# A change to a kernel

A Trainium2 kernel in Tile for eight cores. Each change is traced through the code before it is run; then its result is given, and at the end why.

## The inputs

From the reference program:

~~~python
kernel_name = 'mk_sandwich_d2_jaxref_r8_ad774d'
~~~

The reference program's inputs, by name, type and shape, before any split over the cores:

~~~text
L0_attn_hidden_states: bfloat16 [8, 256, 256]
L0_attn_w_qkv: bfloat16 [256, 768]
L0_attn_b_qkv: bfloat16 [768]
L0_attn_w_proj: bfloat16 [256, 256]
L0_attn_b_proj: bfloat16 [256]
L0_ffn_router_w: bfloat16 [256, 64]
L0_ffn_router_bias: bfloat16 [64]
L0_ffn_wg: bfloat16 [64, 256, 64]
L0_ffn_wu: bfloat16 [64, 256, 64]
L0_ffn_wd: bfloat16 [64, 64, 256]
L0_ffn_swg: bfloat16 [2, 256, 256]
L0_ffn_swu: bfloat16 [2, 256, 256]
L0_ffn_swd: bfloat16 [2, 256, 256]
L1_attn_W_in: bfloat16 [9248, 256]
L1_attn_conv_w: bfloat16 [512, 1, 4]
L1_attn_conv_b: bfloat16 [512]
L1_attn_A_log: bfloat16 [32]
L1_attn_D_param: bfloat16 [512]
L1_attn_dt_bias: bfloat16 [32]
L1_attn_W_out: bfloat16 [256, 512]
L1_ffn_W0: bfloat16 [1024, 256]
L1_ffn_bias0: bfloat16 [1024]
L1_ffn_W1: bfloat16 [256, 1024]
L1_ffn_bias1: bfloat16 [256]
~~~

## The kernel

This version passes the check below.

~~~python
import math
import numpy as np
import ml_dtypes
from concourse import mybir
import concourse.bass as bass
BF = mybir.dt.bfloat16
F32 = mybir.dt.float32
ACTF = mybir.ActivationFunctionType
ALU = mybir.AluOpType
AX = mybir.AxisListType
def input_shard_spec():
    return {"L0_attn_hidden_states": (("core_a", "core_b", "hbm"), None, None)}
def _consts():
    bf = ml_dtypes.bfloat16
    ident = np.eye(128, dtype=np.float32)
    q = np.arange(128)
    mask = np.where(q[None, :] <= q[:, None], 0.0, -1.0e30).astype(np.float32)
    rows = np.zeros((2, 1280), np.float32)
    rows[0, 0:256] = 1.0
    rows[1, 0:256] = np.arange(256)
    slopes = np.float32([2.0 ** (-0.5 * (i + 1)) for i in range(16)])
    for h in range(16):
        r = slopes[h]
        for s in range(3):
            v = np.float32(np.asarray(r, bf))
            rows[0, 256 + 32 * h + 17 + s] = v
            r = np.float32(r - v)
            rows[1, 768 + 32 * h + 17 + s] = 1.0
        rows[0, 768 + 32 * h + 16] = 1.0
    eh = np.zeros((128, 32), np.float32)
    for s in range(3):
        for h in range(32):
            eh[(0, 64, 96)[s] + h, h] = 1.0
    big = np.concatenate([ident, mask, eh], axis=1).astype(bf)
    rows = rows.astype(bf)
    tri = (q[:, None] <= q[None, :]).astype(np.float32)
    tri2 = (q[:, None] > q[None, :]).astype(np.float32)
    return big, rows, np.concatenate([tri, tri2], axis=1).astype(np.float32)
def kernel(tc, ins, outs):
    nc = tc.nc
    out = outs[0]
    PE, V, A, G = nc.tensor, nc.vector, nc.scalar, nc.gpsimd
    cb_np, row_np, tri_np = _consts()
    row_d = nc.inline_tensor(row_np, name="kconst_row")
    cb_d = nc.inline_tensor(cb_np, name="kconst_bf")
    tri_d = nc.inline_tensor(tri_np, name="kconst_f32")
    def bcast(ap1d, n):
        return bass.AP(tensor=ap1d.tensor, offset=ap1d.offset, ap=[[0, 128], [1, n]])
    from contextlib import ExitStack
    with ExitStack() as es:
        wp = es.enter_context(tc.tile_pool(name="wp", bufs=1))
        sp = es.enter_context(tc.tile_pool(name="sp", bufs=2))
        sm = es.enter_context(tc.tile_pool(name="sm", bufs=2))
        rot = es.enter_context(tc.tile_pool(name="rot", bufs=4))
        pw = es.enter_context(tc.tile_pool(name="pw", bufs=4, space=bass.MemoryType.PSUM))
        pp = es.enter_context(tc.tile_pool(name="pp", bufs=1, space=bass.MemoryType.PSUM))
        pa = es.enter_context(tc.tile_pool(name="pa", bufs=2, space=bass.MemoryType.PSUM))
        def wk(dt=F32):
            return pw.tile([128, 512 if dt == F32 else 1024], dt, name="wk", tag="wk")
        def pk(t, dt=F32):
            return pp.tile([128, 512 if dt == F32 else 1024], dt, name=f"pk{t}", tag=f"pk{t}")
        def acc():
            return pa.tile([128, 512], F32, name="acc", tag="acc")
        x_in = ins["L0_attn_hidden_states"]
        cst = wp.tile([128, 288], BF, name="cst")
        rowc = wp.tile([128, 1280], BF, name="rowc")
        bA = wp.tile([128, 1024], BF, name="bA")
        wqkv = wp.tile([128, 2, 768], BF, name="wqkv")
        va = wp.tile([128, 2, 16, 17], BF, name="va")
        mhalf = wp.tile([128, 1], F32, name="mhalf")
        bB = wp.tile([128, 1824], BF, name="bB")
        zer = wp.tile([128, 272], BF, name="zer")
        wqp = wp.tile([128, 2, 16, 32], BF, name="wqp", tag="at_wqp")
        wkp = wp.tile([128, 2, 16, 32], BF, name="wkp", tag="at_wkp")
        npads = [wp.tile([128, 512], BF, name=f"npad{t}") for t in range(2)]
        xball = wp.tile([128, 2, 256], BF, name="xball")
        xb = [xball[:, t, :] for t in range(2)]
        nc.sync.dma_start(out=xball[:], in_=x_in[0].rearrange("(t p) n -> p t n", t=2))
        nc.sync.dma_start(out=wqkv[:], in_=ins["L0_attn_w_qkv"].rearrange("(k p) n -> p k n", k=2))
        G.memset(mhalf[:], -0.5)
        G.memset(rowc[:], 0.0)
        V.memset(wkp[:], 0.0)
        V.memset(bA[:], 0.0)
        V.memset(wqp[:], 0.0)
        A.dma_start(out=cst[:], in_=cb_d[:, :])
        nc.sync.dma_start(out=rowc[0:2, :], in_=row_d[:, :])
        nc.sync.dma_start(out=bA[0:1, 0:768], in_=ins["L0_attn_b_qkv"].rearrange("(o n) -> o n", o=1))
        nc.sync.dma_start(out=bA[0:1, 768:1024], in_=ins["L0_attn_b_proj"].rearrange("(o n) -> o n", o=1))
        A.preload_act_table_set("exp_and_others")
        V.memset(zer[:], 0.0)
        G.memset(bB[:], 0.0)
        ident, mask, eh = cst[:, 0:128], cst[:, 128:256], cst[:, 256:288]
        posrow, browq, browk = rowc[:, 0:256], rowc[:, 256:768], rowc[:, 768:1280]
        onesrow = rowc[:, 0:128]
        wproj = wp.tile([128, 2, 256], BF, name="wproj")
        nc.sync.dma_start(out=wproj[:], in_=ins["L0_attn_w_proj"].rearrange("(k p) n -> p k n", k=2))
        rw = wp.tile([128, 2, 64], BF, name="rw")
        nc.sync.dma_start(out=rw[:], in_=ins["L0_ffn_router_w"].rearrange("(p k) n -> p k n", k=2))
        rbias = wp.tile([128, 64], BF, name="rbias")
        nc.sync.dma_start(out=rbias[:], in_=bcast(ins["L0_ffn_router_bias"][:], 64))
        alog = wp.tile([128, 32], BF, name="alog")
        nc.sync.dma_start(out=alog[:], in_=bcast(ins["L1_attn_A_log"][:], 32))
        Win = ins["L1_attn_W_in"]
        cw = wp.tile([128, 512, 4], BF, name="cw")
        wvT = wp.tile([128, 2, 512], BF, name="wvT")
        nc.sync.dma_start(out=cw[:].rearrange("p a b -> p (a b)"), in_=bcast(ins["L1_attn_conv_w"][:, :, :].flatten(), 2048))
        nc.sync.dma_start_transpose(out=wvT[:], in_=Win[0:512, :])
        swg = wp.tile([128, 2, 2, 256], BF, name="swg")
        nc.sync.dma_start(out=swg[:], in_=ins["L0_ffn_swg"].rearrange("s (p k) f -> p s k f", k=2))
        swu = wp.tile([128, 2, 2, 256], BF, name="swu")
        nc.sync.dma_start(out=swu[:], in_=ins["L0_ffn_swu"].rearrange("s (p k) f -> p s k f", k=2))
        swd = wp.tile([128, 4, 256], BF, name="swd")
        nc.sync.dma_start(out=swd[:], in_=ins["L0_ffn_swd"].rearrange("s (m p) d -> p (s m) d", p=128))
        NCH = 8
        NTANH = 4
        wg, wu, wd = [], [], []
        for c in range(NCH):
            a = wp.tile([128, 8, 2, 64], BF, name=f"wg{c}")
            nc.sync.dma_start(out=a[:], in_=ins["L0_ffn_wg"][8 * c:8 * c + 8].rearrange("e (p k) f -> p e k f", k=2))
            b = wp.tile([128, 8, 2, 64], BF, name=f"wu{c}")
            nc.sync.dma_start(out=b[:], in_=ins["L0_ffn_wu"][8 * c:8 * c + 8].rearrange("e (p k) f -> p e k f", k=2))
            d = wp.tile([128, 4, 256], BF, name=f"wd{c}")
            nc.sync.dma_start(out=d[:], in_=ins["L0_ffn_wd"][8 * c:8 * c + 8].rearrange("(m e) f d -> (e f) m d", e=2))
            wg.append(a)
            wu.append(b)
            wd.append(d)
        tri = wp.tile([128, 256], F32, name="tri")
        nc.sync.dma_start(out=tri[:], in_=tri_d[:, :])
        Dbc = wp.tile([128, 512], BF, name="Dbc")
        nc.sync.dma_start(out=Dbc[:], in_=bcast(ins["L1_attn_D_param"][:], 512))
        for nm, o, n in (("L1_attn_conv_b", 0, 512), ("L1_attn_dt_bias", 512, 32), ("L1_ffn_bias0", 544, 1024), ("L1_ffn_bias1", 1568, 256)):
            nc.sync.dma_start(out=bB[0:1, o:o + n], in_=ins[nm].rearrange("(o n) -> o n", o=1))
        wgtT = wp.tile([128, 2, 512], BF, name="wgtT")
        nc.sync.dma_start_transpose(out=wgtT[:], in_=Win[512:1024, :])
        wdtT = wp.tile([128, 2, 32], BF, name="wdtT")
        nc.sync.dma_start_transpose(out=wdtT[:], in_=Win[9216:9248, :])
        wBT, wCT = [], []
        for c in range(4):
            a = wp.tile([128, 2, 1024], BF, name=f"wBT{c}", tag=f"wBTt{c}")
            nc.sync.dma_start_transpose(out=a[:], in_=Win[1024 + 1024 * c:2048 + 1024 * c, :])
            b = wp.tile([128, 2, 1024], BF, name=f"wCT{c}")
            nc.sync.dma_start_transpose(out=b[:], in_=Win[5120 + 1024 * c:6144 + 1024 * c, :])
            wBT.append(a)
            wCT.append(b)
        woT = wp.tile([128, 4, 256], BF, name="woT")
        nc.sync.dma_start_transpose(out=woT[:], in_=ins["L1_attn_W_out"][:, :])
        w0T = []
        w1T = []
        for k in range(2):
            a = wp.tile([128, 1, 1024], BF, name=f"w0T{k}")
            nc.sync.dma_start_transpose(out=a[:], in_=ins["L1_ffn_W0"][:, 128 * k:128 * k + 128])
            w0T.append(a[:, 0, :])
            a = wp.tile([128, 4, 256], BF, name=f"w1T{k}")
            nc.sync.dma_start_transpose(out=a[:], in_=ins["L1_ffn_W1"][:, 512 * k:512 * k + 512])
            w1T.append(a)
        qT = wp.tile([128, 4, 256], BF, name="qT", tag="at_qT")
        kT = wp.tile([128, 4, 256], BF, name="kT", tag="at_kT")
        def rstd(mv):
            rs = sm.tile([128, 1], F32, name="rs", tag="rs", bufs=4)
            ve = sm.tile([128, 1], F32, name="ve", tag="ve", bufs=4)
            V.tensor_scalar(ve[:], mv[:, 1:2], 1e-5, None, op0=ALU.add)
            G.tensor_tensor(rs[:], ve[:], mhalf[:], op=ALU.pow)
            return rs
        def stats(src):
            st = sm.tile([128, 6], F32, name="st", tag="st", bufs=4)
            V.bn_stats(out=st[:], in_=src)
            mv = sm.tile([128, 2], F32, name="mv", tag="mv", bufs=4)
            V.bn_aggr(out=mv[:], in_=st[:])
            return mv, rstd(mv)
        def norm(src, dst):
            mv, rs = stats(src)
            V.tensor_scalar(dst, src, mv[:, 0:1], rs[:], op0=ALU.subtract, op1=ALU.mult)
        def post(y, xold, name):
            mv, rs = stats(y)
            tmp = sp.tile([128, 256], F32, name="lnt", tag="lnt")
            V.tensor_scalar(tmp[:], y, mv[:, 0:1], None, op0=ALU.subtract)
            xn = sp.tile([128, 256], F32, name=name, tag="x2" if name == "x2" else "x13")
            V.scalar_tensor_tensor(xn[:], tmp[:], rs[:], xold, op0=ALU.mult, op1=ALU.add)
            return xn
        def transT(t, src_aps, dst, eng, ps=None):
            ps = pk(t, BF) if ps is None else ps
            n = len(src_aps)
            for i, s in enumerate(src_aps):
                PE.transpose(ps[:, 128 * i:128 * i + 128], s, ident)
            o = ps[:, 0:128 * n].rearrange("p (k n) -> p k n", k=n)
            if eng is A:
                A.copy(dst, o)
            else:
                V.tensor_copy(dst, o)
        def v4(ps):
            return ps[:].rearrange("p (a b) -> p a b", a=4)
        wj = wp.tile([128, 4, 2, 512], BF, name="wj")
        aexp = wp.tile([128, 32], F32, name="aexp")
        def attn(t):
            T = slice(128 * t, 128 * t + 128)
            def banks(diag, lhs, rhs):
                bks = [wk() for _ in range(4)]
                if diag:
                    for i in range(4):
                        PE.matmul(v4(bks[i]), lhs, rhs.rearrange("p (o n) -> p o n", o=1).broadcast_to([128, 4, 128]), start=True, stop=True)
                return bks
            if t == 0:
                b1 = banks(True, ident, mask)
            xn = sp.tile([128, 256], BF, name="xn1", tag="xn", bufs=3)
            mv, rs = stats(xb[t])
            yield
            V.tensor_scalar(xn[:], xb[t], mv[:, 0:1], rs[:], op0=ALU.subtract, op1=ALU.mult)
            xT = sp.tile([128, 2, 128], BF, name="x1T", tag="xT", bufs=4)
            transT(t, [xn[:, 0:128], xn[:, 128:256]], xT[:], V)
            yield
            def vproj():
                ps = pk(1 - t)
                for k in range(2):
                    PE.matmul(ps[:, 0:256], xT[:, k, :], wqkv[:, k, 512:768], start=(k == 0), stop=False)
                PE.matmul(ps[:, 0:256], onesrow, bA[:, 512:768], start=False, stop=True)
                A.copy(va[:, t, :, 0:16], ps[:, 0:256].rearrange("p (h d) -> p h d", h=16))
            for (w, br, dst) in ((wkp, browk, kT), (wqp, browq, qT)):
                ps = pk(0 if w is wkp else 1)
                for m in range(4):
                    o = ps[:, 128 * m:128 * m + 128]
                    for k in range(2):
                        PE.matmul(o, w[:, k, 4 * m:4 * m + 4, :], xT[:, k, :], start=(k == 0), stop=False)
                    PE.matmul(o, br[:, 128 * m:128 * m + 128], posrow[:, T], start=False, stop=True)
                A.copy(dst[:, :, T], v4(ps))
                if t == 1 and w is wqp:
                    vproj()
                yield
            mx = []
            for kt in range(t + 1):
                K = slice(128 * kt, 128 * kt + 128)
                nm = sm.tile([128, 4, 4], F32, name="nm", tag="nm")
                for i in range(4):
                    if t == 0:
                        bk = b1[i]
                    else:
                        bk = pk(i % 2)
                        if kt == t:
                            PE.matmul(v4(bk), ident, mask.rearrange("p (o n) -> p o n", o=1).broadcast_to([128, 4, 128]), start=True, stop=True)
                    for m in range(4):
                        R = slice(32 * i, 32 * i + 32)
                        PE.matmul(bk[:, 128 * m:128 * m + 128], qT[R, m, T], kT[R, m, K], start=(kt != t), stop=True, skip_group_check=True)
                    V.tensor_reduce(nm[:, :, i], v4(bk), axis=AX.X, op=ALU.max, negate=True)
                    if t == 1:
                        yield
                mx.append(nm)
            if t == 0:
                yield
                vproj()
            npad = npads[t]
            dst = npad[:].rearrange("p (a b) -> p a b", a=16)[:, :, 16]
            if t == 0:
                V.tensor_copy(dst, mx[0][:].rearrange("p a b -> p (a b)"))
            else:
                V.tensor_tensor(dst, mx[0][:].rearrange("p a b -> p (a b)"), mx[1][:].rearrange("p a b -> p (a b)"), op=ALU.min)
            yield
            ps = wk(BF) if t == 0 else pk(0, BF)
            for m in range(4):
                PE.transpose(ps[:, 128 * m:128 * m + 128], npad[:, 128 * m:128 * m + 128], ident)
            q2 = sp.tile([128, 4, 128], BF, name="q2", tag="w1k", bufs=4)
            V.tensor_tensor(q2[:], qT[:, :, T], ps[:, 0:512].rearrange("p (a b) -> p a b", a=4), op=ALU.add)
            yield
            av = acc()
            PE.matmul(av[:, 0:272], ident, zer[:], start=True, stop=True, skip_group_check=True)
            n = 4 * (t + 1)
            ps_ = {}
            for idx in range(n + 3):
                if idx < n:
                    kt, i = idx // 4, idx % 4
                    K = slice(128 * kt, 128 * kt + 128)
                    bk = wk()
                    if kt == t:
                        PE.matmul(v4(bk), mask, ident.rearrange("p (o n) -> p o n", o=1).broadcast_to([128, 4, 128]), start=True, stop=True)
                    for m in range(4):
                        R = slice(32 * i, 32 * i + 32)
                        PE.matmul(bk[:, 128 * m:128 * m + 128], kT[R, m, K], q2[R, m, :], start=(kt != t), stop=True, skip_group_check=True)
                    p = rot.tile([128, 4, 128], BF, name="P", tag="P", bufs=5)
                    A.activation(p[:], v4(bk), ACTF.Exp)
                    ps_[idx] = p
                if idx >= 3:
                    kt, i = (idx - 3) // 4, (idx - 3) % 4
                    p = ps_.pop(idx - 3)
                    for m in range(4):
                        h = 4 * m + i
                        PE.matmul(av[:, 17 * h:17 * h + 17], p[:, m, :], va[:, kt, h, :], start=False, stop=True, skip_group_check=True)
                if t == 1 and idx in (3, 7):
                    yield
            yield
            av3 = av[:, 0:272].rearrange("p (h d) -> p h d", h=16)
            ri = sm.tile([128, 16], F32, name="ri", tag="ri")
            V.reciprocal(ri[:], av3[:, :, 16])
            at = sp.tile([128, 256], BF, name="at", tag="at")
            V.tensor_tensor(at[:].rearrange("p (h d) -> p h d", h=16), av3[:, :, 0:16], ri[:].rearrange("p (h o) -> p h o", o=1).broadcast_to([128, 16, 16]), op=ALU.mult)
            yield
            aT = sp.tile([128, 2, 128], BF, name="aT", tag="xT", bufs=4)
            transT(t, [at[:, 0:128], at[:, 128:256]], aT[:], V, wk(BF) if t == 0 else pk(1, BF))
            yield
            y = wk() if t == 0 else pk(1)
            for k in range(2):
                PE.matmul(y[:, 0:256], aT[:, k, :], wproj[:, k, :], start=(k == 0), stop=False)
            PE.matmul(y[:, 0:256], onesrow, bA[:, 768:1024], start=False, stop=True)
            mv, rs = stats(y[:, 0:256])
            tmp = sp.tile([128, 256], F32, name="lnt", tag="lnt")
            V.tensor_scalar(tmp[:], y[:, 0:256], mv[:, 0:1], None, op0=ALU.subtract)
            yield
            xn = sp.tile([128, 256], F32, name="x1", tag="x13")
            V.scalar_tensor_tensor(xn[:], tmp[:], rs[:], xb[t], op0=ALU.mult, op1=ALU.add)
            X1[t] = xn
            yield
        def moe(t):
            x1 = X1[t]
            xn = sp.tile([128, 256], BF, name="xn2", tag="xn", bufs=3)
            norm(x1[:], xn[:])
            xn_k = xn[:].rearrange("p (n k) -> p k n", k=2)
            xT = sp.tile([128, 2, 128], BF, name="x2T", tag="xT", bufs=4)
            transT(t, [xn_k[:, 0, :], xn_k[:, 1, :]], xT[:], V)
            yield
            lg = pk(t)
            for k in range(2):
                PE.matmul(lg[:, 0:64], xT[:, k, :], rw[:, k, :], start=(k == 0), stop=(k == 1))
            sel = sm.tile([128, 64], F32, name="sel", tag="sel")
            V.tensor_tensor(sel[:], lg[:, 0:64], rbias[:], op=ALU.add)
            m8 = sm.tile([128, 8], F32, name="m8", tag="m8")
            V.max(m8[:], sel[:])
            nmx = sm.tile([128, 1], F32, name="nmx", tag="nmx")
            V.tensor_reduce(nmx[:], lg[:, 0:64], axis=AX.X, op=ALU.max, negate=True)
            ee = sm.tile([128, 64], F32, name="ee", tag="ee")
            A.activation(ee[:], lg[:, 0:64], ACTF.Exp, bias=nmx[:])
            em = sm.tile([128, 64], F32, name="em", tag="em")
            ssum = sm.tile([128, 1], F32, name="ssum", tag="ssum")
            V.scalar_tensor_tensor(em[:], sel[:], m8[:, 3:4], ee[:], op0=ALU.is_ge, op1=ALU.mult, accum_out=ssum[:])
            rsum = sm.tile([128, 1], F32, name="rsum", tag="rsum")
            V.reciprocal(rsum[:], ssum[:])
            cmb = sm.tile([128, 64], F32, name="cmb", tag="cmb")
            V.tensor_scalar(cmb[:], em[:], rsum[:], None, op0=ALU.mult)
            yield
            y = acc()
            order = [NCH] + list(range(NCH))
            hs = {}
            for ci in range(NCH + 2):
                if ci <= NCH:
                    c = order[ci]
                    g, u = wk(), wk()
                    for (ps, w, sw) in ((g, wg, swg), (u, wu, swu)):
                        for k in range(2):
                            rhs = w[c][:, :, k, :] if c < NCH else sw[:, :, k, :]
                            PE.matmul(ps[:], xT[:, k, :], rhs, start=(k == 0), stop=(k == 1))
                    sg = rot.tile([128, 512], BF, name="sg", tag="ra0")
                    gu = rot.tile([128, 512], BF, name="gu", tag="rb")
                    if t == 0 and ci < NTANH:
                        th = rot.tile([128, 512], F32, name="th", tag="th", bufs=1)
                        A.activation(th[:], g[:], ACTF.Tanh, scale=0.5)
                        V.scalar_tensor_tensor(sg[:], th[:], 1.0, g[:], op0=ALU.add, op1=ALU.mult)
                        V.scalar_tensor_tensor(gu[:], sg[:], 0.5, u[:], op0=ALU.mult, op1=ALU.mult)
                    else:
                        A.activation(sg[:], g[:], ACTF.Silu)
                        V.tensor_tensor(gu[:], sg[:], u[:], op=ALU.mult)
                    if c < NCH:
                        h = rot.tile([128, 512], BF, name="h", tag="rc")
                        G.tensor_tensor(h[:].rearrange("p (e f) -> p e f", e=8), gu[:].rearrange("p (e f) -> p e f", e=8), cmb[:, 8 * c:8 * c + 8].rearrange("p (e o) -> p e o", o=1).broadcast_to([128, 8, 64]), op=ALU.mult)
                    else:
                        h = gu
                    hs[ci] = h
                if ci > 0:
                    c = order[ci - 1]
                    h = hs.pop(ci - 1)
                    hT = rot.tile([128, 4, 128], BF, name="hT", tag="P", bufs=5)
                    transT(t, [h[:, 128 * j:128 * j + 128] for j in range(4)], hT[:], A if ci % 2 else V, wk(BF) if t == 0 and ci < NTANH else None)
                    for j in range(4):
                        rhs = wd[c][:, j, :] if c < NCH else swd[:, j, :]
                        PE.matmul(y[:, 0:256], hT[:, j, :], rhs, start=(ci == 1 and j == 0), stop=(ci == NCH + 1 and j == 3))
                yield
            X2[t] = post(y[:, 0:256], x1[:], "x2")
            yield
        x3T = wp.tile([128, 2, 259], BF, name="x3T")
        BT0 = [wp.tile([128, 8, 128], BF, name=f"BT0_{i}", tag=f"at_{n}") for i, n in enumerate(("wqp", "wkp", "qT", "kT"))]
        mst = {}
        c3s = [wp.tile([128, 128], BF, name=f"c3_{t}") for t in range(2)]
        def mamba(t):
            x2 = X2[t]
            xn = sp.tile([128, 256], BF, name="xn3", tag="xn", bufs=3)
            norm(x2[:], xn[:])
            o0 = 3 + 128 * t
            transT(t, [xn[:, 0:128], xn[:, 128:256]], x3T[:, :, o0:o0 + 128], V)
            xt = [x3T[:, k, o0:o0 + 128] for k in range(2)]
            yield
            dps = pk(t)
            for k in range(2):
                PE.matmul(dps[:, 0:32], xt[k], wdtT[:, k, :], start=(k == 0), stop=False)
            PE.matmul(dps[:, 0:32], onesrow, bB[:, 512:544], start=False, stop=True)
            z = sm.tile([128, 32], F32, name="z", tag="z")
            V.tensor_copy(z[:], dps[:, 0:32])
            vps = pk(t)
            for j in range(4):
                for k in range(2):
                    PE.matmul(vps[:], x3T[:, k, 128 * t + j:128 * t + j + 128], wj[:, j, k, :], start=(j == 0 and k == 0), stop=False)
            PE.matmul(vps[:], onesrow, bB[:, 0:512], start=False, stop=True)
            yield
            gps = wk()
            for k in range(2):
                PE.matmul(gps[:], xt[k], wgtT[:, k, :], start=(k == 0), stop=(k == 1))
            val = sp.tile([128, 512], BF, name="val", tag="val")
            gate = sp.tile([128, 512], BF, name="gate", tag="gate")
            for (ps, dst) in ((vps, val), (gps, gate)):
                if t == 0:
                    A.activation(dst[:], ps[:], ACTF.Silu)
                else:
                    xm = rot.tile([128, 512], F32, name="xm", tag="th", bufs=1)
                    V.tensor_scalar(xm[:], ps[:], -80.0, None, op0=ALU.max)
                    A.activation(xm[:], xm[:], ACTF.Exp, scale=-1.0)
                    A.activation(xm[:], xm[:], ACTF.Ln, bias=1.0)
                    A.activation(xm[:], xm[:], ACTF.Exp, scale=-1.0)
                    V.tensor_tensor(dst[:], ps[:], xm[:], op=ALU.mult)
            ab = sm.tile([128, 32], F32, name="ab", tag="ab")
            A.activation(ab[:], z[:], ACTF.Abs)
            yield
            stt = {}
            def proj(g):
                c, o = g // 2, 512 * (g % 2)
                bp, cp = wk(), wk()
                for (ps, w) in ((bp, wBT), (cp, wCT)):
                    for j in range(4):
                        for k in range(2):
                            PE.matmul(ps[:, 128 * j:128 * j + 128], w[c][:, k, o + 128 * j:o + 128 * j + 128], xt[k], start=(k == 0), stop=(k == 1))
                if t == 0:
                    BT = BT0[g // 2][:, 4 * (g % 2):4 * (g % 2) + 4, :]
                else:
                    BT = rot.tile([128, 4, 128], BF, name="BT", tag="BT", bufs=3)[:]
                A.copy(BT, v4(bp))
                CT = rot.tile([128, 4, 128], BF, name="CT", tag=f"ra{t}", bufs=4 - t)
                A.copy(CT[:], v4(cp))
                stt[g] = (BT, CT)
            if t == 0:
                A.preload_act_table_set("natural_log_exp_and_others")
            e1 = sm.tile([128, 32], F32, name="e1", tag="e1")
            A.activation(e1[:], ab[:], ACTF.Exp, scale=-1.0)
            proj(0)
            l1 = sm.tile([128, 32], F32, name="l1", tag="l1")
            A.activation(l1[:], e1[:], ACTF.Ln, bias=1.0)
            dt = sm.tile([128, 32], F32, name="dt", tag="dt")
            V.scalar_tensor_tensor(dt[:], z[:], 0.0, l1[:], op0=ALU.max, op1=ALU.add)
            ld = sm.tile([128, 4, 32], F32, name="ld", tag="ld")
            V.scalar_tensor_tensor(ld[:], dt[:].rearrange("p (o h) -> p o h", o=1).broadcast_to([128, 4, 32]), -1.0, aexp[:].rearrange("p (o h) -> p o h", o=1).broadcast_to([128, 4, 32]), op0=ALU.mult, op1=ALU.mult)
            cps = pk(t)
            PE.matmul(cps[:, 128:256], ld[:].rearrange("p a h -> p (a h)"), tri[:, 0:128], start=True, stop=True)
            PE.matmul(cps[:, 0:32], tri[:, 0:128], ld[:, 0, :], start=True, stop=True)
            PE.matmul(cps[:, 32:64], tri[:, 128:256], ld[:, 0, :], start=True, stop=True)
            c3 = c3s[t]
            V.tensor_copy(c3[:], cps[:, 128:256])
            r1 = sm.tile([128, 128], F32, name="r1", tag="r1", bufs=1)
            V.tensor_tensor(r1[64:128, :], cps[64:128, 128:256], c3[64:128, :], op=ALU.subtract)
            cum = sm.tile([128, 64], F32, name="cum", tag="cum")
            V.tensor_copy(cum[:], cps[:, 0:64])
            V.tensor_copy(c3[64:128, :], r1[64:128, :])
            V.tensor_tensor(c3[96:128, :], r1[96:128, :], c3[96:128, :], op=ALU.subtract)
            yield
            cms = {}
            def cmask(g):
                cm = rot.tile([128, 4, 128], F32, name="cm", tag="cm", bufs=2)
                G.affine_select(cm[:], cum[:, 4 * g:4 * g + 4].rearrange("p (h o) -> p h o", o=1).broadcast_to([128, 4, 128]), [[0, 4], [1, 128]], ALU.is_ge, 1.0e30, base=0, channel_multiplier=-1)
                cms[g] = cm
            if t == 0:
                cmask(0)
            proj(1)
            dv = sp.tile([128, 512], BF, name="dv", tag="w1k", bufs=4)
            G.tensor_tensor(dv[:], val[:], Dbc[:], op=ALU.mult)
            if t == 0:
                cmask(1)
                es0 = sm.tile([128, 32], F32, name="es0", tag="es0")
                A.activation(es0[:], cum[:, 32:64], ACTF.Exp)
                vs = wp.tile([128, 512], BF, name="vs")
                V.tensor_tensor(vs[:].rearrange("p (h d) -> p h d", h=32), val[:].rearrange("p (h d) -> p h d", h=32), es0[:].rearrange("p (h o) -> p h o", o=1).broadcast_to([128, 32, 16]), op=ALU.mult)
                mst["vs"] = vs
            else:
                ec = sm.tile([128, 32], F32, name="ec", tag="ec")
                A.activation(ec[:], cum[:, 0:32], ACTF.Exp)
            yield
            if t == 1:
                cmask(0)
                cmask(1)
            Y = acc()
            PE.matmul(Y[:], ident, dv[:], start=True, stop=True, skip_group_check=True)
            if t == 1:
                Yo = acc()
                PE.matmul(Yo[:], ident, zer[:, 0:1].broadcast_to([128, 512]), start=True, stop=True, skip_group_check=True)
            Ls = {}
            yTs = []
            def half(q):
                C = slice(256 * q, 256 * q + 256)
                yg = sp.tile([128, 256], BF, name="yg", tag="yg")
                if t == 0:
                    V.tensor_tensor(yg[:], Y[:, C], gate[:, C], op=ALU.mult)
                else:
                    y1 = sp.tile([128, 256], F32, name="y1", tag="y1", bufs=1)
                    V.tensor_tensor(y1[:].rearrange("p (h d) -> p h d", h=16), Yo[:, C].rearrange("p (h d) -> p h d", h=16), ec[:, 16 * q:16 * q + 16].rearrange("p (h o) -> p h o", o=1).broadcast_to([128, 16, 16]), op=ALU.mult)
                    y2 = sp.tile([128, 256], F32, name="y2", tag="y2", bufs=1)
                    V.tensor_tensor(y2[:], Y[:, C], y1[:], op=ALU.add)
                    V.tensor_tensor(yg[:], y2[:], gate[:, C], op=ALU.mult)
                yT = sp.tile([128, 2, 128], BF, name="yT", tag="yT", bufs=4)
                transT(t, [yg[:, 0:128], yg[:, 128:256]], yT[:], V, wk(BF))
                yTs.append(yT)
            for gi in range(9):
                if gi < 8:
                    g = gi
                    db = pk(t)
                    for j in range(4):
                        h = 4 * g + j
                        PE.matmul(db[:, 128 * j:128 * j + 128], eh[:, h:h + 1].broadcast_to([128, 128]), c3[:], start=True, stop=True)
                    df = rot.tile([128, 4, 128], F32, name="df", tag="df", bufs=2)
                    V.tensor_tensor(df[:], v4(db), cms.pop(g)[:], op=ALU.subtract)
                    if g + 2 < 8:
                        cmask(g + 2)
                    L = rot.tile([128, 4, 128], BF, name="L", tag="rb")
                    A.activation(L[:], df[:], ACTF.Exp)
                    Ls[g] = L
                if gi > 0:
                    g = gi - 1
                    BT, CT = stt.pop(g)
                    L = Ls.pop(g)
                    cbp = wk()
                    for j in range(4):
                        PE.matmul(cbp[:, 128 * j:128 * j + 128], BT[:, j, :], CT[:, j, :], start=True, stop=True)
                    M = rot.tile([128, 4, 128], BF, name="M", tag="P", bufs=5)
                    V.tensor_tensor(M[:], v4(cbp), L[:], op=ALU.mult)
                    if t == 1:
                        cop = wk()
                        for j in range(4):
                            PE.matmul(cop[:, 128 * j:128 * j + 128], BT0[g // 2][:, 4 * (g % 2) + j, :], CT[:, j, :], start=True, stop=True)
                        Mo = rot.tile([128, 4, 128], BF, name="Mo", tag="rc")
                        if g % 2 == 1:
                            A.copy(Mo[:], v4(cop))
                        else:
                            V.tensor_copy(Mo[:], v4(cop))
                    for j in range(4):
                        h = 4 * g + j
                        PE.matmul(Y[:, 16 * h:16 * h + 16], M[:, j, :], val[:, 16 * h:16 * h + 16], start=False, stop=True, skip_group_check=True)
                    if t == 1:
                        for j in range(4):
                            h = 4 * g + j
                            PE.matmul(Yo[:, 16 * h:16 * h + 16], Mo[:, j, :], mst["vs"][:, 16 * h:16 * h + 16], start=False, stop=True, skip_group_check=True)
                if gi + 2 < 8:
                    proj(gi + 2)
                if gi in (6, 8):
                    half(gi // 2 - 3)
                yield
            yo = pk(t)
            for i in range(4):
                PE.matmul(yo[:, 0:256], yTs[i // 2][:, i % 2, :], woT[:, i, :], start=(i == 0), stop=(i == 3))
            X3[t] = post(yo[:, 0:256], x2[:], "x3")
            yield
        every = [wp.tile([128, 8, 256], BF, name=f"every{t}", tag=f"wBTt{t}") for t in range(2)]
        mine = wp.tile([128, 2, 256], BF, name="mine")
        def ffn(t):
            x3 = X3[t]
            xn = sp.tile([128, 256], BF, name="xn4", tag="xn", bufs=3)
            norm(x3[:], xn[:])
            xT = sp.tile([128, 2, 128], BF, name="x4T", tag="xT", bufs=4)
            transT(t, [xn[:, 0:128], xn[:, 128:256]], xT[:], V)
            hT = []
            yield
            for g in range(2):
                ps = wk()
                for j in range(4):
                    n = 4 * g + j
                    o = ps[:, 128 * j:128 * j + 128]
                    for k in range(2):
                        PE.matmul(o, w0T[k][:, 128 * n:128 * n + 128], xT[:, k, :], start=(k == 0), stop=False)
                    PE.matmul(o, bB[:, 544 + 128 * n:544 + 128 * n + 128], onesrow, start=False, stop=True)
                hh = rot.tile([128, 4, 128], BF, name="hT", tag="P", bufs=5)
                A.activation(hh[:], v4(ps), ACTF.Gelu)
                hT.append(hh)
            y = pk(t)
            for n in range(8):
                PE.matmul(y[:, 0:256], hT[n // 4][:, n % 4, :], w1T[n // 4][:, n % 4, :], start=(n == 0), stop=False)
            PE.matmul(y[:, 0:256], onesrow, bB[:, 1568:1824], start=False, stop=True)
            mv, rs = stats(y[:, 0:256])
            tmp = sp.tile([128, 256], F32, name="lnt", tag="lnt")
            V.tensor_scalar(tmp[:], y[:, 0:256], mv[:, 0:1], None, op0=ALU.subtract)
            V.scalar_tensor_tensor(mine[:, t, :], tmp[:], rs[:], x3[:], op0=ALU.mult, op1=ALU.add)
            yield
        X1, X2, X3 = {}, {}, {}
        def run(g, n=1000):
            for _ in range(n):
                if next(g, "end") == "end":
                    return
        gens = {"a": [attn(0), attn(1)], "m": [moe(0), moe(1)], "s": [mamba(0), mamba(1)], "f": [ffn(0), ffn(1)]}
        def go(spec):
            for w in spec.split():
                run(gens[w[0]]["AB".index(w[1])], int(w[2:] or 1))
        ET = mybir.EngineType
        with tc.manual_schedule(engines={ET.Activation, ET.Pool, ET.DVE}):
            go("aA1 aB1 aA1")
            for k in range(2):
                V.tensor_copy(wkp[:, k, :, 0:16], wqkv[:, k, 256:512].rearrange("p (h d) -> p h d", h=16))
                A.mul(wqp[:, k, :, 0:16], wqkv[:, k, 0:256].rearrange("p (h d) -> p h d", h=16), 1.0 / 16.0)
            V.tensor_copy(browk[0:1].rearrange("p (h c) -> p h c", h=16)[:, :, 0:16], bA[0:1, 256:512].rearrange("p (h d) -> p h d", h=16))
            A.mul(browq[0:1].rearrange("p (h c) -> p h c", h=16)[:, :, 0:16], bA[0:1, 0:256].rearrange("p (h d) -> p h d", h=16), 1.0 / 16.0)
            G.memset(va[:], 1.0)
            for t in range(2):
                G.memset(npads[t][:], 0.0)
            G.memset(x3T[:, :, 0:3], 0.0)
            A.activation(aexp[:], alog[:], ACTF.Exp)
            go("aB1 aA2 aB1")
            for j in range(4):
                for k in range(2):
                    G.tensor_tensor(wj[:, j, k, :], wvT[:, k, :], cw[:, :, j], op=ALU.mult)
        with tc.manual_schedule(engines={ET.Activation, ET.Pool, ET.DVE, ET.PE}):
            go("aA1 aB1 aA1 aB1 aA1 aB1 aA1 aB4 aA1 aB1 aA1 aB2 aA1 aB1 aA1 aB1 mA1 aB2")
        with tc.manual_schedule(engines={ET.Activation, ET.DVE}):
            go("mA1 aB1 mA1 aB1 mA1 aB2 mB1 mA1 mB1 mA1 mB1 mA1")
        with tc.manual_schedule(engines={ET.Activation}):
            go("mB1 mA1 mB1 mA1 mB1 mA1 mB1 mA1 mB1 mA2 sA1 mB1 sA1 mB1 sA1")
            go("mB3 sA1")
        go("mB9 sA1 sB1 sA1 sB1 sA2 sB1 sA1 sB1 sA1 sB1 sA4 sB1 sA1 sB2 fA1 sB4")
        with tc.manual_schedule(engines={ET.Activation}):
            go("sB3 fA9 fB9")
        with tc.collective(replica_groups=[list(range(8))], shared_outs=[every[0][:], every[1][:]], sems=2) as cc:
            s0, s1 = cc.sems
            for t, s in ((0, s0), (1, s1)):
                cc.remote_dma_broadcast_einops(every[t][:], mine[:, t], remote_sem=s, repeat="R p f -> S p R f")
            for t, s in ((0, s0), (1, s1)):
                cc.wait_inc(s, 16, acquire=[every[t][:]])
        for t in range(2):
            nc.sync.dma_start(out=out[:, 128 * t:128 * t + 128, :].rearrange("r p f -> p r f"), in_=every[t][:])
~~~

## The check

Each version is built for the chip and then run in the instruction-level simulator with its race detector on. The run must end, and the outputs must be finite and agree with the reference within bounds. A version can fail by a data race, a semaphore race, a deadlock, NaN or inf, wrong values, a read of memory that it has not written, or a refusal by the build. The simulator fills memory that was never written with NaN and refuses most reads of bytes that still belong to an earlier tile. Tile gives a tile its slot at its first write; tiles of one tag take their slots in the order in which the code first writes them, while other ready work may be reordered; a deadlock over slots is found when the kernel is built.

## Change 1, to the kernel above

~~~diff
--- before.py
+++ after.py
@@ -112,7 +112,7 @@
         swd = wp.tile([128, 4, 256], BF, name="swd")
         nc.sync.dma_start(out=swd[:], in_=ins["L0_ffn_swd"].rearrange("s (m p) d -> p (s m) d", p=128))
         NCH = 8
-        NTANH = 4
+        NTANH = 3
         wg, wu, wd = [], [], []
         for c in range(NCH):
             a = wp.tile([128, 8, 2, 64], BF, name=f"wg{c}")
@@ -226,26 +226,42 @@
                     vproj()
                 yield
             mx = []
-            for kt in range(t + 1):
+            blocks = [(kt, i) for kt in range(t + 1) for i in range(4)]
+            bks = {}
+            def score(n):
+                kt, i = blocks[n]
                 K = slice(128 * kt, 128 * kt + 128)
-                nm = sm.tile([128, 4, 4], F32, name="nm", tag="nm")
-                for i in range(4):
-                    if t == 0:
-                        bk = b1[i]
-                    else:
-                        bk = pk(i % 2)
-                        if kt == t:
-                            PE.matmul(v4(bk), ident, mask.rearrange("p (o n) -> p o n", o=1).broadcast_to([128, 4, 128]), start=True, stop=True)
-                    for m in range(4):
-                        R = slice(32 * i, 32 * i + 32)
-                        PE.matmul(bk[:, 128 * m:128 * m + 128], qT[R, m, T], kT[R, m, K], start=(kt != t), stop=True, skip_group_check=True)
-                    V.tensor_reduce(nm[:, :, i], v4(bk), axis=AX.X, op=ALU.max, negate=True)
-                    if t == 1:
-                        yield
-                mx.append(nm)
+                if t == 0:
+                    bk = b1[i]
+                else:
+                    bk = pk(i % 2)
+                    if kt == t:
+                        PE.matmul(v4(bk), ident, mask.rearrange("p (o n) -> p o n", o=1).broadcast_to([128, 4, 128]), start=True, stop=True)
+                for m in range(4):
+                    R = slice(32 * i, 32 * i + 32)
+                    PE.matmul(bk[:, 128 * m:128 * m + 128], qT[R, m, T], kT[R, m, K], start=(kt != t), stop=True, skip_group_check=True)
+                bks[n] = bk
+            def reduce(n):
+                kt, i = blocks[n]
+                if i == 0:
+                    mx.append(sm.tile([128, 4, 4], F32, name="nm", tag="nm"))
+                V.tensor_reduce(mx[kt][:, :, i], v4(bks.pop(n)), axis=AX.X, op=ALU.max, negate=True)
             if t == 0:
+                for n in range(4):
+                    score(n)
+                    reduce(n)
                 yield
                 vproj()
+                yield
+                b2 = banks(True, mask, ident)
+            else:
+                score(0)
+                yield
+                for n in range(8):
+                    if n < 7:
+                        score(n + 1)
+                    reduce(n)
+                    yield
             npad = npads[t]
             dst = npad[:].rearrange("p (a b) -> p a b", a=16)[:, :, 16]
             if t == 0:
@@ -253,7 +269,7 @@
             else:
                 V.tensor_tensor(dst, mx[0][:].rearrange("p a b -> p (a b)"), mx[1][:].rearrange("p a b -> p (a b)"), op=ALU.min)
             yield
-            ps = wk(BF) if t == 0 else pk(0, BF)
+            ps = pa.tile([128, 1024], BF, name="npT", tag="acc") if t == 0 else pk(0, BF)
             for m in range(4):
                 PE.transpose(ps[:, 128 * m:128 * m + 128], npad[:, 128 * m:128 * m + 128], ident)
             q2 = sp.tile([128, 4, 128], BF, name="q2", tag="w1k", bufs=4)
@@ -261,28 +277,29 @@
             yield
             av = acc()
             PE.matmul(av[:, 0:272], ident, zer[:], start=True, stop=True, skip_group_check=True)
-            n = 4 * (t + 1)
+            blocks2 = [(kt, i) for kt in range(t, -1, -1) for i in range(4)]
+            n = len(blocks2)
             ps_ = {}
-            for idx in range(n + 3):
+            for idx in range(n + 4):
                 if idx < n:
-                    kt, i = idx // 4, idx % 4
+                    kt, i = blocks2[idx]
                     K = slice(128 * kt, 128 * kt + 128)
-                    bk = wk()
-                    if kt == t:
-                        PE.matmul(v4(bk), mask, ident.rearrange("p (o n) -> p o n", o=1).broadcast_to([128, 4, 128]), start=True, stop=True)
+                    bk = b2[i] if t == 0 else wk()
                     for m in range(4):
                         R = slice(32 * i, 32 * i + 32)
-                        PE.matmul(bk[:, 128 * m:128 * m + 128], kT[R, m, K], q2[R, m, :], start=(kt != t), stop=True, skip_group_check=True)
+                        PE.matmul(bk[:, 128 * m:128 * m + 128], kT[R, m, K], q2[R, m, :], start=(t == 1), stop=True, skip_group_check=True)
                     p = rot.tile([128, 4, 128], BF, name="P", tag="P", bufs=5)
                     A.activation(p[:], v4(bk), ACTF.Exp)
+                    if t == 1 and kt == 1:
+                        G.affine_select(p[:], p[:], [[0, 4], [1, 128]], ALU.is_ge, 0.0, base=0, channel_multiplier=-1)
                     ps_[idx] = p
-                if idx >= 3:
-                    kt, i = (idx - 3) // 4, (idx - 3) % 4
-                    p = ps_.pop(idx - 3)
+                if idx >= 4:
+                    kt, i = blocks2[idx - 4]
+                    p = ps_.pop(idx - 4)
                     for m in range(4):
                         h = 4 * m + i
                         PE.matmul(av[:, 17 * h:17 * h + 17], p[:, m, :], va[:, kt, h, :], start=False, stop=True, skip_group_check=True)
-                if t == 1 and idx in (3, 7):
+                if idx in ((0, 1, 2, 3, 5) if t == 0 else (3, 5, 7)):
                     yield
             yield
             av3 = av[:, 0:272].rearrange("p (h d) -> p h d", h=16)
@@ -604,12 +621,12 @@
                 for k in range(2):
                     G.tensor_tensor(wj[:, j, k, :], wvT[:, k, :], cw[:, :, j], op=ALU.mult)
         with tc.manual_schedule(engines={ET.Activation, ET.Pool, ET.DVE, ET.PE}):
-            go("aA1 aB1 aA1 aB1 aA1 aB1 aA1 aB4 aA1 aB1 aA1 aB2 aA1 aB1 aA1 aB1 mA1 aB2")
+            go("aA1 aB1 aA1 aB1 aA1 aB1 aA1 aB1 aA2 aB1 aA2 aB1 aA1 aB1 aA1 aA1 aB1 aA1 aB1 aA1 aB1 aB1 aA1 aB1 aB1 mA1 aB1")
         with tc.manual_schedule(engines={ET.Activation, ET.DVE}):
-            go("mA1 aB1 mA1 aB1 mA1 aB2 mB1 mA1 mB1 mA1 mB1 mA1")
+            go("mA1 aB4 mA1 aB2 mB1 mA1 mB1 mA2 mB1")
         with tc.manual_schedule(engines={ET.Activation}):
-            go("mB1 mA1 mB1 mA1 mB1 mA1 mB1 mA1 mB1 mA2 sA1 mB1 sA1 mB1 sA1")
-            go("mB3 sA1")
+            go("mA1 mB1 mA1 mB1 mA1 mB1 mA1 mB1 mA1 mB1 mA2 sA1 mB1 sA1 mB1 sA1")
+            go("mB2 sA1")
         go("mB9 sA1 sB1 sA1 sB1 sA2 sB1 sA1 sB1 sA1 sB1 sA4 sB1 sA1 sB2 fA1 sB4")
         with tc.manual_schedule(engines={ET.Activation}):
             go("sB3 fA9 fB9")
~~~

### Trace

1. The hunks in order.
   - `NTANH` goes from 4 to 3. It selects Tanh or Silu in `moe(0)`, and `wk` or `pk0` for one transpose.
   - The max pass becomes `score(n)`/`reduce(n)`, with `pk0`/`pk1` one block ahead for t=1. For t=0, `b2 = banks(True, mask, ident)` fills four `wk` banks early.
   - `npT` (bf16, 1024 wide) takes a slot of tag `acc` for t=0.
   - The exp loop uses `blocks2`, which puts the diagonal block first for t=1. Its lag is 4 on tag `P` (5 bufs). Its yields are new. For t=1 the mask matmul is replaced by `G.affine_select(p[:], p[:], ...)` after Exp.
   - The `go` strings are rewritten.

2. Yield counts. `attn(0)` now yields 4 times up to q, then after the scores (5), vproj (6), npad (7), q2 (8), idx 0, 1, 2, 3, 5 (9 to 13), the loop end (14), `at` (15), `aT` (16), `y` (17) and x1 (18). Block one runs A to 4. Block two adds 1+1+1+1+2+2+1+1+1+1+1+1 = 14, giving 18, so `X1[0]` is set before `mA1`.
   `attn(1)` yields 4, then score(0) (5), eight reduces (6 to 13), npad (14), q2 (15), idx 3, 5, 7 (16 to 18), the end (19), then 20, 21, 22 and 23. Block one gives 3, block two adds 14 for 17, and `aB4` and `aB2` bring it to 23. `X1[1]` therefore exists before the first `mB1`.

3. The moe counts. Each `moe` yields 2 + 10 + 1 = 13 times. mA runs 1 + (1+1+1+2) = 6, then 5 + 2, which is 13 before `sA1` reads `X2[0]`. mB runs 3, then 5+1+1, then 2, which is 12, and `mB9` ends it before `sB1`. No generator reads a missing key.

4. `wk` slots (4). `b1` is written in A's first segment and reduced in segment 5. `b2` is first written in segment 7, after those four reduces. Exp at idx 0 to 3 releases `b2`; `aT` and `y` then take `wk` in segments 16 and 17; B's idx 0 to 3 follow in its segment 16. Does any holder need a release that is written later, under manual PE order? Each releasing read is emitted earlier, so there is no cycle.

5. `b2` accumulation. `PE.matmul(v4(bk), mask, ident...broadcast, start=True...)` sets the bits of all 512 columns of its bank. Later `start=(t == 1)` is False for t=0, so the scores add to the mask. Does another write clear those bits in between? The transposes meanwhile go to `npT`, which is in another bank. The Trainium skill (PSUM) limits a first matmul's clearing to its own bank. For t=1, four `start=True` writes to disjoint columns have nothing accumulating after them, so data stays. The values are as intended.

6. `pk0`/`pk1`. B's vproj uses `pk0` and A's vproj uses `pk1`. B's score(0) goes to `pk0`, then score(1) goes to `pk1` after A's copy, emitted earlier. At a middle trip, n=3, score(4) writes `pk0`, whose reader reduce(2) came in the previous trip. At the last trip, n=7, no score is issued and reduce(7) reads `pk1`. The transpose into `pk0` follows reduce(6). `mA1` takes `pk0` after q2 has been emitted. These close.

7. `acc` (2 slots). The first writes are npT, A's `av`, B's `av`, mA `y` and mB `y`. B's `av` needs npT, which is released by A's q2 in segment 8. mA `y` needs A's `av`, released in segment 15. mB `y` needs B's `av`, released in B segment 20, and mB is at 0 then. Both tile shapes are 2 KiB, one bank.

8. Tag `P` (5 slots) with lag 4. At idx 4 the fifth tile is written while four are live, then idx 0's tile is consumed. idx 5 takes that slot. For t=1 the last trip, idx 11, consumes tile 7. A's tiles are done in segment 14, before B's first. The moe `hT` starts in mA's ci=1, after B's segment 19. For `nm` (2 slots), B's second tile needs A's, which was read by the npad copy in segment 7.

9. NTANH. At ci=3, `transT` falls to `pk0`, whose `lg` was read in the router segment. Sigmoid by Tanh and Silu give the same function. This closes.

10. The select's sense. `PE.matmul(bk, kT[R, m, K], q2[R, m, :])` puts keys on partitions and queries on the free axis. The select keeps −p + q ≥ 0, that is key ≤ query. Operands are SBUF, legal for Pool. The pattern and multiplier match the existing `cmask`. `av` reads after it.

11. What does Exp now see before the select? `posrow` rows are 1 and position. `browq` holds the slope pieces at 17 to 19 and `browk` holds 1 × position there, so a score carries slope × key position. `browk` element 16 is 1, which brings in −max from `npad`. That max is taken over allowed keys only, since `score` still adds `mask` when `kt == t`.
    For head 0 the slope is 2^-0.5 = 0.7071. Take query 128 and key 255 (block kt=1, i=0, m=0). The max is at least slope·128 plus the content term. The unmasked argument is about 0.7071 × 127 = 89.8 plus a content difference and the bf16 rounding of the max (spacing 0.5 near 90).

12. fp32 overflows above exp(88.72), and bf16 has about the same limit. So 89.8 gives inf in `A.activation(p[:], v4(bk), ACTF.Exp)` unless content terms take away more than about 1.1. Those weights are not printed. The q projection is scaled by 1/16, so these terms are probably small. Key 254 gives 89.1, also above. The earlier code added −1e30 first, and Exp then gave 0.

13. Does the select cure it? It replaces the element with 0.0, so `av` and the outputs would be finite. The inf still stands in `p` between the ACT write and the Pool write. The code elsewhere guards against just this: `V.tensor_scalar(xm[:], ps[:], -80.0, None, op0=ALU.max)` before an Exp, although Ln then Exp(−) would carry inf to 0. How strictly the simulator objects to an intermediate inf is not printed.

14. Weighing. Schedule, slots, banks and mask sense close. The one fault met is the overflow in B's diagonal exponentials, which happens on every schedule for the steepest head. If intermediate infs are tolerated, the version would pass, because the select overwrites them before the PE reads. The forecast is that inf appears on the way, first in idx 0 of `attn(1)`.

Verdict before the run: it produces NaN or inf (chance of passing: 36 in 100).

### Result

The version produced NaN or inf.

~~~text
concourse.bass_interp.WorkerFailure: Worker process crashed during simulation: 1 (exit code 1), 2 (exit code 1), 3 (exit code 1), 4 (exit code 1), 5 (exit code 1), 6 (exit code 1), 7 (exit code 1), 8 (exit code 1)
Worker 1 raised bass_rust.NonfiniteError: dt.float32@wk_556_set:[[512, 128], [1, 512]]_acted has 3 nonfinite elements, 0.00457763671875%
(The other workers' errors are in this exception's `raised`, and on stderr.)
~~~

## Trying a fix

Steps 11 and 12 found it. The 3 nonfinite elements in the Exp of `wk_556` match head 0's unmasked pairs at key-minus-query distance 127 (one) and 126 (two), while 125 gives 88.4. A cap before Exp keeps the new select; allowed scores lie far below it.

~~~diff
--- before.py
+++ after.py
@@ -289,4 +289,6 @@
                         R = slice(32 * i, 32 * i + 32)
                         PE.matmul(bk[:, 128 * m:128 * m + 128], kT[R, m, K], q2[R, m, :], start=(t == 1), stop=True, skip_group_check=True)
+                    if t == 1 and kt == 1:
+                        V.tensor_scalar(bk[:], bk[:], 80.0, None, op0=ALU.min)
                     p = rot.tile([128, 4, 128], BF, name="P", tag="P", bufs=5)
                     A.activation(p[:], v4(bk), ACTF.Exp)
~~~

Every diagonal argument of `attn(1)` is now at most 80, so Exp gives at most about 5.5e34, finite in fp32 and bf16, and the select then writes 0. Allowed scores stay near or below 0 and are unchanged. The new risk is four in-place PSUM operations in the fixed DVE order; each follows its scores and precedes its Exp, so no cycle of slots arises. A later fault hidden by the stop, in the new schedule, is the remaining doubt. Chance of passing: 85 in 100.

The patched version passed the check.

The run confirms the cap: the rest of change 1 passes with it, though the patched version was not run on a chip. The patch cures the overflow and keeps the select. It changes no value that reaches `av`, since the select already replaced those infs with 0.0 before the PE read `p`; the cap only quiets the check's test for finite activation results. It gives up a direct step from scores to Exp, since each diagonal Exp of `attn(1)` now waits for a Vector write. For i = 1 to 3 the position term peaks at 63.5, so the cap is likely needed at i = 0 alone. No other place needs mending.

## Why change 1 failed

The deciding rule is in the message: a nonfinite activation result stops the run, before the select can write 0.0. Before the change, the mask matmul added about −1e30 to each later key ahead of Exp, which then gave 0. The subtracted maximum never protected those keys, because `reduce` takes it with `mask` added.

On a chip only the checker objects: the select replaces those elements with 0.0 before the `av` matmuls read `p`.

The trace in hindsight. The forecast was right, and by the real cause. Steps 11 and 12 decided it, and both hold. Step 12 guessed that the content terms are small, since the weights are not printed; the count of 3 fits that. Step 13 left open whether the checker tolerates an intermediate inf; the message settles that it does not. The slot and bank closings of steps 4 to 8 were not what stopped this run. The patched version keeps the change's slots and banks, adds only the cap in the Vector order, and passes, which supports those closings and the select's sense in step 10.

To carry over. When a causal mask moves from before an exponential to after it, compute the largest unmasked argument against the maximum actually subtracted (here slope × key distance) and compare it with 88.72, because this checker stops on an inf even if a later select would erase it.
